# A change to a kernel

A Trainium2 kernel in raw Bass. Each change is traced through the code before it is run; then its result is given, and at the end why.

## The kernel

This version passes the check below. Parts that the changes do not touch are left out, as marked.

~~~python
from contextlib import ExitStack
import concourse.bass as bass
from concourse import mybir
F32 = mybir.dt.float32
BF16 = mybir.dt.bfloat16
I32 = mybir.dt.int32
ALU = mybir.AluOpType
ACT = mybir.ActivationFunctionType
AX_X = mybir.AxisListType.X
PE_ENGINE = mybir.EngineType.PE
P = 128
H = 32
PIECE = 125
BATCH = 25
U = 16
EPS = 1e-5
LOG_P = 7
def ceil_div(a, b):
    return -(-a // b)
def build(nc, x, src, dst, edge_attr, edge_type, W_in, b_in, W_h0, b_h0, W_h1, b_h1, W_out, b_out,
          Ws, Wa, weight, w_comp, out):
    N, D = x.shape
    E = src.shape[0]
    B, _, DO = weight.shape
    R = w_comp.shape[0]
    WINDOWS = ceil_div(N, P)
    LAST = N - (WINDOWS - 1) * P
    CHUNKS = E // P
    PAIRS = CHUNKS + WINDOWS - 1
    TRIPS = ceil_div(PAIRS, 2 * U)
    BLOCKS = ceil_div(2 * U * TRIPS, P)
    PAIR_COLS = BLOCKS * P
    PIECES = CHUNKS // PIECE
    GROUPS = ceil_div(WINDOWS, 4)
    ROW2 = DO + 1
    BANK = 512
    WB = BANK // H
    ACC_BANKS = ceil_div(WINDOWS, WB)
# ... lines 39 to 50 stand in the diff
        ctx.enter_context(nc.allow_non_contiguous_dma(reason="small tiles, node rows of 64 bytes"))
        def sb(name, shape, dt=F32):
            return ctx.enter_context(nc.sbuf_tensor(name, shape, dt))
# ... lines 54 to 69 stand in the diff
        vecs = sb("vecs", [P, 3, D])
        wcomp_t = sb("wcomp_t", [B, R])
        bases = sb("bases", [B, D, DO])
        wrel_rows = sb("wrel_rows", [R, D, DO])
        wrel = sb("wrel", [D, R * DO])
        pair_data = sb("pair_data", [P, 4, PAIR_COLS])
        idx1 = pair_data[:, 0, :].bitcast(I32)
        dst_rel = pair_data[:, 1, :]
        idx2 = pair_data[:, 2, :].bitcast(I32)
        e_edge = pair_data[:, 3, :]
        pair_w = sb("pair_w", [1, PAIR_COLS], I32)
        staged = sb("staged", [P, 2, U], I32)
        onehot = sb("onehot", [P, 2, U, P])
        rows1 = sb("rows1", [P, 2, U, H])
# ... lines 84 to 94 stand in the diff
        rnew = sb("rnew", [P, WINDOWS])
        stat = sb("stat", [P, WINDOWS])
        src_part = sb("src_part", [P, WINDOWS])
        dst_part = sb("dst_part", [P, WINDOWS])
        h_in = sb("h_in", [P, 2, D])
        h_t = sb("h_t", [D, 2, P])
        ybuf = sb("ybuf", [P, 2, R, ROW2])
        scratch = pair_data[:, :, :].rearrange("p a b -> p (a b)")
        used = [0]
        def carve(n, dt=F32):
            words = n if dt != BF16 else ceil_div(n, 2)
            v = scratch[:, used[0]:used[0] + words]
            used[0] += words
            assert used[0] <= 4 * PAIR_COLS
            return v if dt == F32 else v.bitcast(dt)
        attr = carve(2 * PIECE * D).rearrange("p (a k f) -> p a k f", a=2, k=PIECE)
        prod = carve(PIECE * D).rearrange("p (k f) -> p k f", k=PIECE)
        src_p = carve(2 * PIECE, I32).rearrange("p (a k) -> p a k", a=2)
        typ_p = carve(2 * PIECE, I32).rearrange("p (a k) -> p a k", a=2)
# ... lines 114 to 136 stand in the diff
        win_128 = sb("win_128", [P, BLOCKS])
        win_c = sb("win_c", [P, BLOCKS])
        win_t = sb("win_t", [BLOCKS, P], I32)
# ... lines 140 to 147 left out
        ps = ctx.enter_context(nc.psum_tensor("ps", [P, 8, BANK], F32))
        ps_flat = ps[:, :, :].rearrange("p b n -> p (b n)")
        acc = ps_flat[:, 0:WINDOWS * H].rearrange("p (w f) -> p w f", f=H)
        tally = ps[:, 7, 0:WINDOWS]
        s_const = sem("constants_made")
        s_iota = sem("iotas_made")
        s_w = sem("weights_loaded")
        s_bd_zero = sem("blockdiag_zeroed")
        s_bd = sem("blockdiag_loaded")
# ... lines 157 to 167 left out
        s_rec = [sem(f"records_made_{h}") for h in range(2)]
        s_rec_st = [sem(f"records_stored_{h}") for h in range(2)]
        s_hot = [sem(f"src_onehots_made_{h}") for h in range(2)]
        s_hot_used = [sem(f"src_onehots_used_{h}") for h in range(2)]
# ... lines 172 to 182 left out
        s_srt_oh = sem("sort_onehots_made")
        s_srt_ps = sem("sort_ranks_in_psum")
        s_srt_pos = sem("sort_places_ready")
# ... lines 186 to 194 stand in the diff
        s_wt = sem("pair_windows_copied")
        s_wt_st = sem("pair_windows_stored")
        s_wt_ld = sem("pair_windows_loaded")
# ... lines 198 to 204 left out
        s_feat = sem("features_ready")
        s_ft_ps = sem("features_turned")
        s_ft = sem("features_turned_copied")
        s_lin = sem("linear_in_psum")
        s_act = sem("group_of_table_made")
        s_tab = sem("node_table_stored")
        s_idx = [sem(f"indices_staged_{h}") for h in range(2)]
        s_rows = [[sem(f"rows_gathered_{l}_{h}") for h in range(2)] for l in range(5)]
        s_oh = [sem(f"dst_onehots_made_{h}") for h in range(2)]
        s_msg = [sem(f"messages_made_{h}") for h in range(2)]
        s_mm = [sem(f"rows_summed_{h}") for h in range(2)]
        s_acc = sem("sums_complete")
        s_norm = sem("first_norm_done")
        s_hin = sem("window_staged")
        s_ht_ps = sem("window_turned")
        s_ht = sem("window_turned_copied")
        s_y_ps = [[sem(f"relation_products_{k}_in_psum_{h}") for h in range(2)] for k in range(3)]
        s_ycp_a = [sem(f"relation_rows_copied_by_act_{h}") for h in range(2)]
        s_ycp_v = [sem(f"relation_rows_copied_by_dve_{h}") for h in range(2)]
        s_y_st = [sem(f"relation_rows_stored_{h}") for h in range(2)]
        s_begun = sem("gathers_begun")
        s_store = sem("stores_begun")
        s_fin = sem("result_ready")
        s_done = sem("result_stored")
        HALVES = (0, 1)
# ... lines 230 to 235 left out
        def pieces(eng, step):
            with eng.Fori(0, PIECES // 2) as i:
                for h in HALVES:
                    step(i, h, (i * 2 + h) * PIECE)
            step(PIECES // 2, 0, (PIECES - 1) * PIECE)
# ... lines 241 to 246 stand in the diff
            v_flat = weight.rearrange("b i o -> (b i o)").rearrange("(i b o) -> b i o", i=D, b=B)
            sp.dma_start(bases[:, :, :], v_flat).then_inc(s_w, 16)
            sp.dma_start(dst_all, dst_grid).then_inc(s_dst, 16)
            sp.wait_ge(s_x0, 1)
# ... lines 251 to 277 stand in the diff
            sp.wait_ge(s_wrel_sb, 1)
            sp.dma_start(wrel_dram.rearrange("(i r) o -> r i o", i=D), wrel_rows[:, :, :]).then_inc(s_wrel_st, 16)
# ... lines 280 to 318 stand in the diff
            sp.dma_start(out[0:FULL, :].rearrange("(w p) f -> p w f", p=P), x0[:, 0:WINDOWS - 1, :]
                         ).then_inc(s_done, 16)
            sp.dma_start(out[FULL:N, :], x0[0:LAST, WINDOWS - 1, :]).then_inc(s_done, 16)
            sp.wait_ge(s_done, 32)
        @block.gpsimd
        def _(pool):
            pool.iota(iota[:, :], [[1, P]], base=0, channel_multiplier=0,
                      allow_small_or_imprecise_dtypes=True).then_inc(s_iota, 1)
            pool.iota(pcol[:, :], [[0, 1]], base=0, channel_multiplier=1,
# ... lines 328 to 342 stand in the diff
                    pool.indirect_dma_start(rec_sorted, bass.IndirectOffsetOnAxis(ap=srt_pos_i[:, 0:1], axis=0),
                                            srt_rec[:, :], None).then_inc(s_srt_out, 16)
            pool.wait_ge(s_cidx, 1)
            rec_rows = rec.rearrange("(c e) f -> c (e f)", e=P)
            for b in range(BLOCKS):
                if b >= 2:
                    pool.wait_ge(s_turn, b - 1)
                pool.indirect_dma_start(gath[:, b % 2, :, :].rearrange("p e f -> p (e f)"), None, rec_rows,
                                        bass.IndirectOffsetOnAxis(ap=chunk_i[:, b:b + 1], axis=0)
                                        ).then_inc(s_gath[b % 2], 16)
            for l in range(5):
# ... lines 354 to 368 stand in the diff
                                                    bass.IndirectOffsetOnAxis(ap=staged[:, h, u:u + 1], axis=0)
                                                    ).then_inc(s_rows[l][h], 16)
        @block.vector
        def _(v):
            state = {"sem": s_dve, "base": 0, "n": 0, "sq": 0}
            def link(ins):
                state["n"] += 1
                ins.then_inc(state["sem"], 1)
                v.wait_ge(state["sem"], state["base"] + state["n"])
            def steps(i, n, c0):
                state["base"], state["n"] = i * n + c0, 0
            def after(c):
# ... lines 381 to 392 stand in the diff
            v.wait_ge(s_w, 64)
            v.tensor_copy(wa_wide[:, :, :], wide(wa_col[:, :, None], P)).then_inc(s_wide, 1)
            v.wait_ge(s_vec_ps, 1)
            v.tensor_copy(vecs[:, :, :].rearrange("p a f -> p (a f)"), ps[:, 0, 0:3 * D]).then_inc(s_vec, 1)
            v.wait_ge(s_vec, 1)
            v.wait_ge(s_wrel_ps, 1)
            v.tensor_copy(wrel_rows[:, :, :].rearrange("r i o -> r (i o)"), ps[0:R, 1, 0:D * DO]).then_inc(s_wrel_sb, 1)
            LINKS = 2
            v.wait_ge(s_dst, 48)
# ... lines 402 to 408 stand in the diff
                link(v.tensor_scalar(lo_hi[:, 1, :], src_p[:, h, :], LOG_P, None, ALU.logical_shift_right))
                v.tensor_copy(lo_b[:, 0:PIECE], lo_hi[:, 0, :])
                v.tensor_copy(hi_b[:, 0:PIECE], lo_hi[:, 1, :])
                v.tensor_reduce(rec_p[:, h, :, 3], prod, AX_X, ALU.add)
                link(v.scalar_tensor_tensor(out=rec_p[:, h, :, 0], in0=lo_hi[:, 0, :], scalar=float(WINDOWS),
                                            in1=lo_hi[:, 1, :], op0=ALU.mult, op1=ALU.add))
                v.scalar_tensor_tensor(out=rec_p[:, h, :, 2], in0=rec_p[:, h, :, 0], scalar=float(R),
                                       in1=typ_p[:, h, :], op0=ALU.mult, op1=ALU.add).then_inc(s_rec[h], 1)
# ... lines 417 to 428 stand in the diff
            link(v.tensor_scalar(win_all.bitcast(I32), dst_all, LOG_P, None, ALU.logical_shift_right))
            link(v.tensor_copy(win_f, win_all.bitcast(I32)))
            link(v.tensor_tensor(junk[:, 1:CHUNKS], win_f[:, 1:CHUNKS], win_f[:, 0:CHUNKS - 1], ALU.is_lt))
            link(v.tensor_reduce(small[:, 0:1], junk[:, 1:CHUNKS], AX_X, ALU.add))
            link(v.tensor_scalar(edge_pair[:, :], edge_pair[:, :], LOG_P, None, ALU.logical_shift_right))
            link(v.tensor_tensor(small[:, 1:2], edge_pair[:, 0:1], edge_pair[:, 1:2], ALU.is_gt))
            v.tensor_tensor(small[:, 2:3], small[:, 0:1], small[:, 1:2], ALU.add).then_inc(s_viol, 1)
            v.wait_ge(s_viol_ps, 1)
            v.tensor_scalar(small_i[:, 0:1], ps[:, 0, 0:1], 0.0, None, ALU.is_gt).then_inc(s_flag, 1)
            def rsqrt(dest, value):
                state["sq"] += 1
                value.then_inc(s_sq_in, 1)
                v.wait_ge(s_sq, state["sq"])
# ... lines 442 to 450 left out
            with v.If(unsorted):
                with v.Fori(0, WINDOWS) as w:
                    steps(w, 1, c0)
                    link(v.tensor_scalar(junk, win_f, iota[:, bass.ds(w, 1)], None, ALU.is_equal, ALU.add,
                                         accum_out=count[:, bass.ds(w, 1)]))
# ... lines 456 to 463 left out
                with v.Fori(0, CHUNKS) as k:
                    steps(k, SORT_LINKS, c1)
                    v.tensor_scalar(srt_oh[:, :], iota[:, 0:WINDOWS], win_f[:, bass.ds(k, 1)], None,
                                    ALU.is_equal).then_inc(s_srt_oh, 1)
                    v.wait_ge(s_srt_ps, k + 1)
                    link(v.tensor_tensor(srt_sum[:, :], ps[:, 0, 0:WINDOWS], carry[:, :], ALU.add))
                    link(v.tensor_tensor(srt_tmp[:, :], srt_sum[:, :], srt_oh[:, :], ALU.mult))
                    link(v.tensor_reduce(srt_pos[:, :], srt_tmp[:, :], AX_X, ALU.add))
                    link(v.tensor_tensor(carry[:, :], ps[:, 1, 0:WINDOWS], carry[:, :], ALU.add))
# ... lines 473 to 486 stand in the diff
            v.tensor_scalar(win_c[:, :], win_of[:, :], float(WINDOWS - 1), None, ALU.min).then_inc(s_winc, 1)
            v.wait_ge(s_winc, 1)
            v.wait_ge(s_wt_ps, 1)
            v.tensor_copy(win_t[:, :], ps[0:BLOCKS, 2, 0:P]).then_inc(s_wt, 1)
            def copy_turned(b):
                cols = slice(b * P, (b + 1) * P)
                v.wait_ge(s_turn, b + 1)
                v.tensor_copy(idx1[:, cols], ps[:, 3 + b % 2, 0:P])
                v.tensor_copy(dst_rel[:, cols], ps[:, 3 + b % 2, P:2 * P]).then_inc(s_out_v, 1)
            for b in range(BLOCKS):
                v.wait_ge(s_gath[b % 2], 16 * (b // 2 + 1))
                v.tensor_scalar(gath[:, b % 2, :, 1], gath[:, b % 2, :, 1], win_128[:, b:b + 1], None,
                                ALU.subtract).then_inc(s_rel, 1)
# ... lines 500 to 535 stand in the diff
                for k in range(ACC_BANKS):
                    w0, w1 = k * WB, min(WINDOWS, (k + 1) * WB)
                    last = v.tensor_tensor(feat[:, w0:w1, :], acc[:, w0:w1, :],
                                           rcv[:, w0:w1, None].to_broadcast((P, w1 - w0, H)), ALU.mult)
                if l < 3:
                    last.then_inc(s_feat, 1)
                else:
                    link(last)
            z, sq = feat[:, 0:WINDOWS, 0:D], table[:, 0:WINDOWS, 0:D]
            def layer_norm(dest):
                link(v.tensor_reduce(stat[:, :], z, AX_X, ALU.add))
                link(v.tensor_scalar(stat[:, :], stat[:, :], 1.0 / D, None, ALU.mult))
                link(v.tensor_tensor(z, z, wide(stat[:, :, None], D), ALU.subtract))
                link(v.tensor_tensor(sq, z, z, ALU.mult))
                link(v.tensor_reduce(stat[:, :], sq, AX_X, ALU.add))
# ... lines 551 to 560 stand in the diff
            last.then_inc(s_norm, 1)
# ... lines 562 to 586 stand in the diff
                    v.tensor_tensor(msg[:, h, :, 0:DO], rows2[:, h, :, 0:DO], wide(coef[:, h, :, None], DO),
                                    ALU.mult).then_inc(s_msg[h], 1)
            v.wait_ge(s_acc, 5)
            for k in range(ACC_BANKS):
                w0, w1 = k * WB, min(WINDOWS, (k + 1) * WB)
                last = v.tensor_tensor(z[:, w0:w1, :], acc[:, w0:w1, DO:2 * DO],
                                       dst_part[:, w0:w1, None].to_broadcast((P, w1 - w0, DO)), ALU.mult)
            link(last)
            for k in range(ACC_BANKS):
# ... lines 596 to 605 stand in the diff
            sqrt(1)
            for b in range(BLOCKS):
                act.wait_ge(s_turn, b + 1)
                cols = slice(b * P, (b + 1) * P)
# ... lines 610 to 640 stand in the diff
            last.then_inc(s_vec_ps, 1)
            pe.matmul(ps[0:R, 1, 0:D * DO], wcomp_t[:, :], bases[:, :, :].rearrange("b i o -> b (i o)"),
# ... lines 643 to 648 left out
            def piece(i, h, col):
                per = PIECE // BATCH
                for q in range(per):
# ... lines 652 to 658 stand in the diff
            add_zero(tally, False).then_inc(s_hist, 1)
            pe.wait_ge(s_viol, 1)
            pe.matmul(ps[:, 0, 0:1], ones[:, :], small[:, 2:3], start=True, stop=True).then_inc(s_viol_ps, 1)
            pe.wait_ge(s_flag, 1)
            unsorted = pe.value_load(small_i[0:1, 0:1], min_val=0, max_val=1)
            with pe.If(unsorted):
                pe.wait_ge(s_cnt, 1)
                pe.matmul(ps[:, 0, 0:WINDOWS], ones[:, :], count[:, :], start=True, stop=True).then_inc(s_cnt_ps, 1)
                with pe.Fori(0, CHUNKS) as k:
                    pe.wait_ge(s_srt_oh, k + 1)
# ... lines 669 to 674 stand in the diff
                pe.wait_ge(s_rel, b + 1)
                if b >= 2:
                    pe.wait_ge(s_out_a, b - 1)
                    pe.wait_ge(s_out_v, b - 1)
                for f in range(4):
                    bank, col = 3 + b % 2 + 2 * (f // 2), f % 2 * P
                    last = pe.transpose(ps[:, bank, col:col + P], gath[:, b % 2, :, f], ident[:, :])
                last.then_inc(s_turn, 1)
# ... lines 683 to 695 stand in the diff
                if l == 0:
                    add_zero(tally, True)
                with pe.Fori(0, TRIPS) as i:
                    for h in HALVES:
                        pe.wait_ge(s_oh[h], i + (l * TRIPS + 1))
                        made(i, h)
                        for u in range(0, U, 4):
# ... lines 703 to 706 left out
                            for k in range(4):
# ... lines 708 to 711 left out
                                last = pe.matmul(ps_flat[:, bass.ds(windows[k] * H, H)], hot, source[:, h, u + k, :],
                                                 start=False, stop=False, skip_group_check=True)
                        last.then_inc(s_mm[h], 1)
                if l == 0:
                    add_zero(tally, False)
                for k in range(ACC_BANKS):
                    last = add_zero(ps[:, k, :], False)
                last.then_inc(s_acc, 1)
# ... lines 720 to 757 stand in the diff
          "L0_gnn_W_h1": "W_h1", "L0_gnn_b_h1": "b_h1", "L0_gnn_W_out": "W_out", "L0_gnn_b_out": "b_out",
          "L1_gnn_Ws": "Ws", "L1_gnn_Wa": "Wa", "L1_gnn_weight": "weight", "L1_gnn_w_comp": "w_comp"}
# ... lines 760 to 774 left out
~~~

## The check

Each version is built for the chip and then run in the instruction-level simulator with its race detector on. The run must end, and the outputs must be finite and agree with the reference within bounds. A version can fail by a data race, a semaphore race, a deadlock, NaN or inf, wrong values, a read of memory that it has not written, or a refusal by the build. The simulator fills memory that was never written with NaN and refuses most reads of bytes that still belong to an earlier tile. The race detector takes semaphore waits and drains, with what follows from them, as order. Queue order serves between TensorE's matmuls and transposes, except in the row-tile case below; on another engine it does not order a compute instruction's write after an earlier compute instruction's read, whatever the distance. It also counts as data races, when nothing orders them, two engines on one PSUM bank and 32-partition quadrant, reads included; two matmuls from different row tiles of one tiling mode into one bank and quadrant; and two Pool instructions in which different Q7 cores both read or both write the same 16 partitions, the cores being counted from each operand's start partition. A wait on an engine's compute instruction covers its earlier compute instructions. Most reads of SBUF or PSUM bytes last written under another tensor's name are refused, padding included.

## Change 1, to the kernel above

~~~diff
--- before.py
+++ after.py
@@ -39,12 +39,12 @@
     CQ = 25
     CP = CHUNKS // CQ
     assert E == P * CHUNKS and CHUNKS == PIECE * PIECES and PIECES % 2 == 1 and CHUNKS == CP * CQ
-    assert D == DO == 16 and ACC_BANKS <= 7 and WINDOWS <= P and R * DO == 3 * 480 and WINDOWS % 2 == 0
+    assert 2 * U * (TRIPS + 1) <= PAIR_COLS and D == DO == 16 and ACC_BANKS <= 7 and WINDOWS <= P and R * DO == 3 * 480 and WINDOWS % 2 == 0
     tab1 = nc.dram_tensor("node_table", (P * WINDOWS, H), F32).ap()
     tab2 = nc.dram_tensor("node_relation_table", (P * WINDOWS * R, ROW2), F32).ap()
     rec = nc.dram_tensor("edge_records", (E, 4), F32).ap()
     rec_sorted = nc.dram_tensor("edge_records_sorted", (E, 4), F32).ap()
-    keys_dram = nc.dram_tensor("chunk_keys", (CHUNKS,), F32).ap()
+    first_dram = nc.dram_tensor("chunk_first_dst", (CHUNKS,), F32).ap()
     pairw_dram = nc.dram_tensor("pair_windows", (BLOCKS, P), I32).ap()
     wrel_dram = nc.dram_tensor("relation_weights", (D * R, DO), F32).ap()
     with ExitStack() as ctx:
@@ -54,16 +54,16 @@
         def sem(name):
             return ctx.enter_context(nc.semaphore(name))
         iota = sb("iota", [P, P])
-        iota_b = sb("iota_b", [P, P], BF16)
+        iota_b = sb("iota_b", [P, P, BATCH], BF16)
         pcol = sb("pcol", [P, 1])
         ident = sb("ident", [P, P])
         ones = sb("ones", [P, P])
         before = sb("before", [P, P])
         zero_row = sb("zero_row", [1, BANK])
         pair_no = sb("pair_no", [P, BLOCKS])
-        chunk_no = sb("chunk_no", [P, CQ])
+        win_start = sb("win_start", [P, 1])
         blockdiag = sb("blockdiag", [P, 4, P])
-        bias = sb("bias", [P, 4, 4, H])
+        bias = sb("bias", [P, 4, H])
         ws_sb = sb("ws_sb", [DO, D])
         wa_col = sb("wa_col", [DO, 3])
         wa_wide = sb("wa_wide", [DO, 3, P])
@@ -84,11 +84,11 @@
         rows2 = sb("rows2", [P, 2, U, ROW2])
         coef = sb("coef", [P, 2, U])
         msg = sb("msg", [P, 2, U, H])
-        x0 = sb("x0", [P, WINDOWS, D])
+        x0 = sb("x0", [P, WINDOWS + 1, D])
         feat = sb("feat", [P, 4 * GROUPS, H])
         table = sb("table", [P, 4 * GROUPS, H])
-        feat_t = sb("feat_t", [P, 2, P])
-        pre = sb("pre", [P, 4, H])
+        feat_t = sb("feat_t", [P, 2, BANK])
+        pre = sb("pre", [P, 2, WB, H])
         snd = sb("snd", [P, WINDOWS])
         rcv = sb("rcv", [P, WINDOWS])
         root = sb("root", [P, WINDOWS])
@@ -114,23 +114,26 @@
         lo_hi = carve(2 * PIECE, I32).rearrange("p (a k) -> p a k", a=2)
         lo_b = carve(PIECE + 1, BF16)
         hi_b = carve(PIECE + 1, BF16)
-        oh_lo = carve(2 * BATCH * P, BF16).rearrange("p (a k n) -> p a k n", a=2, k=BATCH)
+        oh_lo = carve(2 * BATCH * P, BF16).rearrange("p (a n k) -> p a n k", a=2, k=BATCH)
         oh_hi = ybuf[:, :, :, :].rearrange("p a r f -> p (a r f)")[:, 0:BATCH * WINDOWS].bitcast(BF16).rearrange(
-            "p (a k n) -> p a k n", a=2, k=BATCH)
+            "p (a n k) -> p a n k", a=2, k=BATCH)
         rec_p = table[:, :, :].rearrange("p w f -> p (w f)")[:, 0:2 * PIECE * 4].rearrange(
             "p (a k f) -> p a k f", a=2, k=PIECE)
         one_hots = onehot[:, :, :, :].rearrange("p a u n -> p (a u n)")
         dst_all = feat[:, :, :].rearrange("p w f -> p (w f)")[:, 0:CHUNKS].bitcast(I32)
-        keys = one_hots[:, 0:CHUNKS]
+        first_all = one_hots[:, 0:CHUNKS]
         win_all = scratch[:, 0:CHUNKS]
         win_f = scratch[:, CHUNKS:2 * CHUNKS]
         junk = scratch[:, 2 * CHUNKS:3 * CHUNKS]
+        start_le = scratch[:, 2 * CHUNKS:2 * CHUNKS + BLOCKS * (WINDOWS - 1)].rearrange("p (b w) -> p b w", b=BLOCKS)
         gath = sb("gath", [P, 2, P, 4])
         edge_pair = sb("edge_pair", [P, 2], I32)
         small = sb("small", [P, 8])
         small_i = sb("small_i", [P, 2], I32)
         first = sb("first", [P, CQ])
-        first_i = sb("first_i", [P, CQ], I32)
+        starts = sb("starts", [P, 1])
+        start_diag = sb("start_diag", [P, P])
+        start_row = sb("start_row", [P, WINDOWS])
         chunk_of = sb("chunk_of", [P, BLOCKS])
         chunk_i = sb("chunk_i", [P, BLOCKS], I32)
         win_of = sb("win_of", [P, BLOCKS])
@@ -186,9 +189,11 @@
         s_srt_out = sem("sort_records_scattered")
         s_srt_cp = sem("sorted_records_copied")
         s_first = sem("first_dst_loaded")
-        s_key = sem("chunk_keys_made")
-        s_key_st = sem("chunk_keys_stored")
-        s_key_ld = sem("chunk_keys_spread")
+        s_key_st = sem("first_dst_stored")
+        s_key_ld = sem("first_dst_spread")
+        s_diag = sem("window_starts_on_diagonal")
+        s_start_ps = sem("window_starts_spread")
+        s_le = sem("window_starts_compared")
         s_cidx = sem("pair_chunks_ready")
         s_winc = sem("pair_windows_ready")
         s_wt_ps = sem("pair_windows_turned")
@@ -241,6 +246,9 @@
         block = ctx.enter_context(nc.Block())
         @block.sync
         def _(sp):
+            for h in HALVES:
+                sp.sem_inc(s_rec_st[h], 16)
+                sp.sem_inc(s_y_st[h], 16)
             sp.dma_start(ws_sb[:, :], Ws).then_inc(s_w, 16)
             sp.dma_start(wa_col[:, :], Wa.rearrange("a (k o) -> o (a k)", o=DO)).then_inc(s_w, 16)
             sp.dma_start(wcomp_t[:, :], w_comp.rearrange("r b -> b r")).then_inc(s_w, 16)
@@ -251,27 +259,26 @@
             sp.dma_start(edge_pair[0:P - 1, 0:1], dst_grid[0:P - 1, CHUNKS - 1:CHUNKS]).then_inc(s_dst, 16)
             sp.dma_start(edge_pair[0:P - 1, 1:2], dst_grid[1:P, 0:1]).then_inc(s_dst, 16)
             def piece(i, h, col):
-                sp.wait_ge(s_rec[h], i)
+                sp.wait_ge(s_rec[h], i + 1)
                 sp.dma_start(src_p[:, h, :], src_grid[:, bass.ds(col, PIECE)]).then_inc(s_piece[h], 16)
                 sp.dma_start(typ_p[:, h, :], typ_grid[:, bass.ds(col, PIECE)]).then_inc(s_piece[h], 16)
                 sp.dma_start(attr[:, h, :, :], attr_grid[:, bass.ds(col, PIECE), :]).then_inc(s_piece[h], 16)
                 if h == 0:
                     return
                 for g in HALVES:
-                    sp.wait_ge(s_rec[g], i + 1)
+                    sp.wait_ge(s_rec[g], i + 2)
                     sp.sem_inc(s_store, 1)
                     sp.dma_start(rec_grid[:, bass.ds((i * 2 + g) * PIECE, PIECE), :],
                                  rec_p[:, g, :, :]).then_inc(s_rec_st[g], 16)
             pieces(sp, piece)
-            sp.wait_ge(s_rec[0], PIECES // 2 + 1)
+            sp.wait_ge(s_rec[0], PIECES // 2 + 2)
             sp.dma_start(rec_grid[:, (PIECES - 1) * PIECE:, :], rec_p[:, 0, :, :]).then_inc(s_rec_st[0], 16)
             for l, (w, b) in enumerate(((W_in, b_in), (W_h0, b_h0), (W_h1, b_h1), (W_out, b_out))):
                 k, n = w.shape
                 for q in range(4):
                     sp.wait_ge(s_bd_zero, 1)
                     sp.dma_start(blockdiag[H * q:H * q + k, l, H * q:H * q + n], w).then_inc(s_bd, 16)
-                    sp.dma_start(bias[:, l, q, 0:n],
-                                 b.rearrange("(a n) -> a n", a=1).to_broadcast((P, n))).then_inc(s_bd, 16)
+                sp.dma_start(bias[:, l, 0:n], b.rearrange("(a n) -> a n", a=1).to_broadcast((P, n))).then_inc(s_bd, 16)
             sp.dma_start(x0[:, 0:WINDOWS - 1, :],
                          x[0:FULL, :].rearrange("(w p) f -> p w f", p=P)).then_inc(s_x, 16)
             sp.dma_start(x0[0:LAST, WINDOWS - 1, :], x[FULL:N, :]).then_inc(s_x, 16)
@@ -280,39 +287,39 @@
             sp.wait_ge(s_wrel_st, 16)
             sp.dma_start(wrel[:, :].rearrange("i (r o) -> i r o", r=R),
                          wrel_dram.rearrange("(r i) o -> i r o", i=D)).then_inc(s_wrel, 16)
-            sp.wait_ge(s_rec_st[0], 16 * (PIECES // 2 + 1))
-            sp.wait_ge(s_rec_st[1], 16 * (PIECES // 2))
+            sp.wait_ge(s_rec_st[0], 16 * (PIECES // 2 + 2))
+            sp.wait_ge(s_rec_st[1], 16 * (PIECES // 2 + 1))
             sp.wait_ge(s_flag, 1)
             unsorted = sp.value_load(small_i[0:1, 0:1], min_val=0, max_val=1)
             with sp.If(unsorted):
                 with sp.Fori(0, CHUNKS) as k:
-                    sp.wait_ge(s_srt_out, k * 16)
+                    sp.wait_ge(s_srt_out, k * 16 + 16)
                     sp.dma_start(srt_rec[:, :], rec_grid[:, bass.ds(k, 1), :].rearrange("p k f -> p (k f)")
                                  ).then_inc(s_srt_in, 16)
-                sp.wait_ge(s_srt_out, 16 * CHUNKS)
+                sp.wait_ge(s_srt_out, 16 * CHUNKS + 16)
                 sp.dma_start(rec.rearrange("(p k) f -> p (k f)", p=P),
                              rec_sorted.rearrange("(p k) f -> p (k f)", p=P)).then_inc(s_srt_cp, 16)
                 sp.wait_ge(s_srt_cp, 16)
             sp.dma_start(first[0:CP, :], rec.rearrange("(p q r) f -> p q r f", q=CQ, r=P)[:, :, 0, 1]
                          ).then_inc(s_first, 16)
-            sp.wait_ge(s_key, 1)
-            sp.dma_start(keys_dram.rearrange("(p q) -> p q", q=CQ), first[0:CP, :]).then_inc(s_key_st, 16)
+            sp.wait_ge(s_first, 16)
+            sp.dma_start(first_dram.rearrange("(p q) -> p q", q=CQ), first[0:CP, :]).then_inc(s_key_st, 16)
             sp.wait_ge(s_key_st, 16)
-            sp.dma_start(keys, keys_dram.rearrange("(a c) -> a c", a=1).to_broadcast((P, CHUNKS))
+            sp.dma_start(first_all, first_dram.rearrange("(a c) -> a c", a=1).to_broadcast((P, CHUNKS))
                          ).then_inc(s_key_ld, 16)
             sp.wait_ge(s_wt, 1)
             sp.dma_start(pairw_dram, win_t[:, :]).then_inc(s_wt_st, 16)
             sp.wait_ge(s_wt_st, 16)
             sp.dma_start(pair_w[0:1, :], pairw_dram.rearrange("(a b) p -> a (b p)", a=1)).then_inc(s_wt_ld, 16)
             for l in range(4):
-                sp.wait_ge(s_act, GROUPS * (l + 1))
+                sp.wait_ge(s_act, ACC_BANKS * (l + 1))
                 sp.dma_start(tab1.rearrange("(p w) f -> p (w f)", p=P),
                              table[:, 0:WINDOWS, :].rearrange("p w f -> p (w f)")).then_inc(s_tab, 16)
             tab2_rows = tab2.rearrange("(p w r) f -> p w (r f)", p=P, w=WINDOWS)
             with sp.Fori(0, WINDOWS // 2) as i:
                 for h in HALVES:
-                    sp.wait_ge(s_ycp_a[h], i + 1)
-                    sp.wait_ge(s_ycp_v[h], i + 1)
+                    sp.wait_ge(s_ycp_a[h], i + 2)
+                    sp.wait_ge(s_ycp_v[h], i + 2)
                     sp.dma_start(tab2_rows[:, bass.ds(i * 2 + h, 1), :],
                                  ybuf[:, h, :, :].rearrange("p r f -> p (r f)")[:, None, :]).then_inc(s_y_st[h], 16)
             sp.wait_ge(s_fin, 1)
@@ -328,15 +335,16 @@
                       allow_small_or_imprecise_dtypes=True).then_inc(s_iota, 1)
             pool.iota(pair_no[:, :], [[P, BLOCKS]], base=0, channel_multiplier=1,
                       allow_small_or_imprecise_dtypes=True).then_inc(s_iota, 1)
-            pool.iota(chunk_no[:, :], [[1, CQ]], base=0, channel_multiplier=CQ,
+            pool.iota(win_start[:, :], [[0, 1]], base=0, channel_multiplier=P,
                       allow_small_or_imprecise_dtypes=True).then_inc(s_iota, 1)
             pool.memset(blockdiag[:, :, :], 0.0).then_inc(s_iota, 1)
-            pool.memset(bias[:, :, :, :], 0.0).then_inc(s_iota, 1)
+            pool.memset(bias[:, :, :], 0.0).then_inc(s_iota, 1)
             pool.wait_ge(s_iota, 6)
             pool.memset(zero_row[:, :], 0.0).then_inc(s_bd_zero, 1)
             pool.wait_ge(s_flag, 1)
             unsorted = pool.value_load(small_i[0:1, 0:1], min_val=0, max_val=1)
             with pool.If(unsorted):
+                pool.sem_inc(s_srt_out, 16)
                 with pool.Fori(0, CHUNKS) as k:
                     pool.wait_ge(s_srt_pos, k + 1)
                     pool.sem_inc(s_begun, 1)
@@ -354,15 +362,15 @@
                 rows, tab = (rows1, tab1) if l < 4 else (rows2, tab2)
                 with pool.Fori(0, TRIPS) as i:
                     for h in HALVES:
-                        pool.wait_ge(s_idx[h], i + (l * TRIPS + 1))
+                        pool.wait_ge(s_idx[h], i + (l * (TRIPS + 1) + 1))
                         if l < 4:
-                            pool.wait_ge(s_mm[h], i + l * TRIPS)
+                            pool.wait_ge(s_mm[h], i + (l * TRIPS + 1))
                             pool.wait_ge(s_tab, 16 * (l + 1))
                         else:
-                            pool.wait_ge(s_msg[h], i)
+                            pool.wait_ge(s_msg[h], i + 1)
                             if h == 0:
-                                pool.wait_ge(s_y_st[0], 16 * (WINDOWS // 2))
-                            pool.wait_ge(s_y_st[1], 16 * (WINDOWS // 2))
+                                pool.wait_ge(s_y_st[0], 16 * (WINDOWS // 2 + 1))
+                            pool.wait_ge(s_y_st[1], 16 * (WINDOWS // 2 + 1))
                         pool.sem_inc(s_begun, 1)
                         for u in range(U):
                             pool.indirect_dma_start(rows[:, h, u, :], None, tab,
@@ -381,12 +389,16 @@
                 state["base"], state["n"] = 0, c
             def wide(a, n):
                 return a.to_broadcast((a.shape[0], a.shape[1], n))
+            for h in HALVES:
+                v.sem_inc(s_rec[h], 1)
+                v.sem_inc(s_msg[h], 1)
+                v.sem_inc(s_ycp_v[h], 1)
             v.memset(ones[:, :], 1.0)
             v.memset(x0[:, :, :], 0.0)
             v.memset(edge_pair[:, :], 0).then_inc(s_x0, 1)
             v.wait_ge(s_x0, 1)
             v.wait_ge(s_iota, 6)
-            v.tensor_copy(iota_b[:, :], iota[:, :])
+            v.tensor_copy(iota_b[:, :, :], wide(iota[:, :, None], BATCH))
             v.tensor_scalar(ident[:, :], iota[:, :], pcol[:, 0:1], None, ALU.is_equal)
             v.tensor_scalar(before[:, :], iota[:, :], pcol[:, 0:1], None, ALU.is_gt).then_inc(s_const, 1)
             v.wait_ge(s_const, 1)
@@ -402,7 +414,7 @@
             def piece(i, h, col):
                 steps(i, 2 * LINKS, h * LINKS)
                 v.wait_ge(s_piece[h], i * 48 + 48)
-                v.wait_ge(s_rec_st[h], i * 16)
+                v.wait_ge(s_rec_st[h], i * 16 + 16)
                 v.tensor_scalar(lo_hi[:, 0, :], src_p[:, h, :], P - 1, None, ALU.bitwise_and)
                 v.tensor_copy(rec_p[:, h, :, 1], dst_all[:, bass.ds(col, PIECE)])
                 v.tensor_tensor(prod, attr[:, h, :, :], vecs[:, 1:2, :].to_broadcast((P, PIECE, D)), ALU.mult)
@@ -417,12 +429,13 @@
                 per = PIECE // BATCH
                 for q in range(per):
                     g = (h * per + q) % 2
-                    v.wait_ge(s_hot_used[g], i * per + (h * per + q) // 2)
+                    v.wait_ge(s_hot_used[g], i * per + ((h * per + q) // 2 + 1))
                     cols = slice(q * BATCH, (q + 1) * BATCH)
-                    v.tensor_tensor(oh_lo[:, g, :, :], iota_b[:, None, :].to_broadcast((P, BATCH, P)),
-                                    wide(lo_b[:, cols, None], P), ALU.is_equal)
-                    v.tensor_tensor(oh_hi[:, g, :, :], iota_b[:, None, 0:WINDOWS].to_broadcast((P, BATCH, WINDOWS)),
-                                    wide(hi_b[:, cols, None], WINDOWS), ALU.is_equal).then_inc(s_hot[g], 1)
+                    v.tensor_tensor(oh_lo[:, g, :, :], iota_b[:, :, :],
+                                    lo_b[:, None, cols].to_broadcast((P, P, BATCH)), ALU.is_equal)
+                    v.tensor_tensor(oh_hi[:, g, :, :], iota_b[:, 0:WINDOWS, :],
+                                    hi_b[:, None, cols].to_broadcast((P, WINDOWS, BATCH)), ALU.is_equal
+                                    ).then_inc(s_hot[g], 1)
             pieces(v, piece)
             after(PIECES * LINKS)
             v.wait_ge(s_hist, 1)
@@ -473,14 +486,19 @@
                     v.wait_ge(s_srt_in, k * 16 + 16)
                     v.tensor_copy(srt_pos_i[:, :], srt_pos[:, :]).then_inc(s_srt_pos, 1)
             state.update(sem=s_dve_b, base=0, n=0)
-            v.wait_ge(s_first, 16)
-            link(v.tensor_copy(first_i[0:CP, :], first[0:CP, :]))
-            link(v.tensor_scalar(first_i[0:CP, :], first_i[0:CP, :], LOG_P, None, ALU.logical_shift_right))
-            v.tensor_tensor(first[0:CP, :], first_i[0:CP, :], chunk_no[0:CP, :], ALU.add).then_inc(s_key, 1)
             v.wait_ge(s_key_ld, 16)
-            for b in range(BLOCKS):
-                link(v.tensor_scalar(junk[:, 1:CHUNKS], keys[:, 1:CHUNKS], pair_no[:, b:b + 1], None,
-                                     ALU.is_le, ALU.add, accum_out=chunk_of[:, b:b + 1]))
+            link(v.tensor_scalar(junk[:, 1:CHUNKS], first_all[:, 1:CHUNKS], win_start[:, 0:1], None,
+                                 ALU.is_lt, ALU.add, accum_out=starts[:, 0:1]))
+            link(v.tensor_tensor(starts[:, :], starts[:, :], pcol[:, :], ALU.add))
+            v.tensor_scalar(start_diag[:, :], ident[:, :], starts[:, 0:1], None, ALU.mult).then_inc(s_diag, 1)
+            v.wait_ge(s_start_ps, 1)
+            link(v.tensor_copy(start_row[:, :], ps[:, 1, 0:WINDOWS]))
+            v.tensor_tensor(start_le[:, :, :], start_row[:, None, 1:WINDOWS].to_broadcast((P, BLOCKS, WINDOWS - 1)),
+                            wide(pair_no[:, :, None], WINDOWS - 1), ALU.is_le).then_inc(s_le, 1)
+            v.wait_ge(s_le, 1)
+            link(v.tensor_reduce(win_of[:, :], start_le[:, :, :], AX_X, ALU.add))
+            link(v.tensor_tensor(chunk_of[:, :], pair_no[:, :], win_of[:, :], ALU.subtract))
+            link(v.tensor_scalar(chunk_of[:, :], chunk_of[:, :], float(CHUNKS - 1), None, ALU.min))
             v.tensor_copy(chunk_i[:, :], chunk_of[:, :]).then_inc(s_cidx, 1)
             link(v.tensor_tensor(win_of[:, :], pair_no[:, :], chunk_of[:, :], ALU.subtract))
             v.tensor_scalar(win_128[:, :], win_of[:, :], float(P), None, ALU.mult)
@@ -500,36 +518,41 @@
                 if b:
                     copy_turned(b - 1)
             copy_turned(BLOCKS - 1)
-            v.memset(feat[:, :, :], 0.0)
+            link(v.memset(feat[:, :, :], 0.0))
             v.wait_ge(s_x, 32)
-            v.wait_ge(s_bd, 16 * 32)
-            link(v.memset(pre[:, :, :], 0.0))
-            v.tensor_copy(feat[:, 0:WINDOWS, 0:D], x0[:, :, :]).then_inc(s_feat, 1)
-            flat = lambda t: t.rearrange("p w f -> p (w f)")
+            v.wait_ge(s_bd, 16 * 20)
+            v.tensor_copy(feat[:, 0:WINDOWS, 0:D], x0[:, 0:WINDOWS, :]).then_inc(s_feat, 1)
+            def stage(idx, i, h):
+                v.tensor_copy(staged[:, h, :], idx[:, bass.ds((i * 2 + h) * U, U)]).then_inc(s_idx[h], 1)
+            def first_indices(idx):
+                for h in HALVES:
+                    v.tensor_copy(staged[:, h, :], idx[:, h * U:(h + 1) * U]).then_inc(s_idx[h], 1)
+            def mark_dst(i, h, l):
+                v.wait_ge(s_mm[h], i + (l * TRIPS + 1))
+                v.tensor_tensor(onehot[:, h, :, :], iota[:, None, :].to_broadcast((P, U, P)),
+                                wide(dst_rel[:, bass.ds((i * 2 + h) * U, U)][:, :, None], P), ALU.is_equal
+                                ).then_inc(s_oh[h], 1)
             for l in range(4):
-                for g in range(GROUPS):
-                    n = min(4, WINDOWS - 4 * g)
-                    v.wait_ge(s_lin, l * GROUPS + g + 1)
-                    link(v.tensor_tensor(flat(pre[:, :, :]), ps[:, 2 + g % 2, 0:P], flat(bias[:, l, :, :]), ALU.add))
-                    if g == 0 and l:
+                for k in range(ACC_BANKS):
+                    w0, w1 = k * WB, min(WINDOWS, (k + 1) * WB)
+                    n = w1 - w0
+                    v.wait_ge(s_lin, l * ACC_BANKS + k + 1)
+                    link(v.tensor_tensor(pre[:, k % 2, 0:n, :], ps[:, 2 + k % 2, 0:n * H].rearrange("p (w f) -> p w f", f=H),
+                                         bias[:, l:l + 1, :].to_broadcast((P, n, H)), ALU.add))
+                    if k == 0 and l:
                         v.wait_ge(s_tab, 16 * l)
-                    scale = snd[:, 4 * g:4 * g + n, None].to_broadcast((P, n, H))
+                    scale = wide(snd[:, w0:w1, None], H)
                     if l < 3:
-                        v.scalar_tensor_tensor(out=table[:, 4 * g:4 * g + n, :], in0=pre[:, 0:n, :], scalar=0.0,
+                        v.scalar_tensor_tensor(out=table[:, w0:w1, :], in0=pre[:, k % 2, 0:n, :], scalar=0.0,
                                                in1=scale, op0=ALU.max, op1=ALU.mult).then_inc(s_act, 1)
                     else:
-                        v.tensor_tensor(table[:, 4 * g:4 * g + n, :], pre[:, 0:n, :], scale, ALU.mult
-                                        ).then_inc(s_act, 1)
-                    v.wait_ge(s_act, l * GROUPS + g + 1)
+                        v.tensor_tensor(table[:, w0:w1, :], pre[:, k % 2, 0:n, :], scale, ALU.mult).then_inc(s_act, 1)
+                first_indices(idx1)
                 with v.Fori(0, TRIPS) as i:
                     for h in HALVES:
-                        at = (i * 2 + h) * U
-                        v.wait_ge(s_rows[l][h], i * (16 * U))
-                        v.tensor_copy(staged[:, h, :], idx1[:, bass.ds(at, U)]).then_inc(s_idx[h], 1)
-                        v.wait_ge(s_mm[h], i + l * TRIPS)
-                        v.tensor_tensor(onehot[:, h, :, :], iota[:, None, :].to_broadcast((P, U, P)),
-                                        wide(dst_rel[:, bass.ds(at, U)][:, :, None], P), ALU.is_equal
-                                        ).then_inc(s_oh[h], 1)
+                        mark_dst(i, h, l)
+                        v.wait_ge(s_rows[l][h], i * (16 * U) + 16 * U)
+                        stage(idx1, i + 1, h)
                 v.wait_ge(s_acc, l + 1)
                 if l == 0:
                     rsqrt(rcv[:, :], v.tensor_scalar(stat[:, :], tally, 1.0, None, ALU.max))
@@ -551,10 +574,10 @@
                 rsqrt(stat[:, :], v.tensor_scalar(stat[:, :], stat[:, :], 1.0 / D, EPS, ALU.mult, ALU.add))
                 return v.tensor_tensor(dest, z, wide(stat[:, :, None], D), ALU.mult)
             v.wait_ge(s_tab, 16 * 4)
-            link(v.tensor_tensor(z, z, x0[:, :, :], ALU.add))
-            link(layer_norm(x0[:, :, :]))
+            link(v.tensor_tensor(z, z, x0[:, 0:WINDOWS, :], ALU.add))
+            link(layer_norm(x0[:, 0:WINDOWS, :]))
             for k, part in ((0, src_part), (2, dst_part)):
-                link(v.tensor_tensor(sq, x0[:, :, :], vecs[:, k:k + 1, :].to_broadcast((P, WINDOWS, D)), ALU.mult))
+                link(v.tensor_tensor(sq, x0[:, 0:WINDOWS, :], vecs[:, k:k + 1, :].to_broadcast((P, WINDOWS, D)), ALU.mult))
                 last = v.tensor_reduce(part[:, :], sq, AX_X, ALU.add)
                 if k == 0:
                     link(last)
@@ -562,25 +585,21 @@
             third = R // 3
             with v.Fori(0, WINDOWS // 2) as i:
                 for h in HALVES:
-                    v.wait_ge(s_y_st[h], i * 16)
+                    v.wait_ge(s_y_st[h], i * 16 + 16)
                     v.tensor_copy(ybuf[:, h, :, DO:ROW2],
                                   src_part[:, bass.ds(i * 2 + h, 1)][:, :, None].to_broadcast((P, R, 1)))
                     for k in (1, 2):
-                        v.wait_ge(s_y_ps[k][h], i + 1)
+                        v.wait_ge(s_y_ps[k][h], i + k)
                         last = v.tensor_copy(ybuf[:, h, k * third:(k + 1) * third, 0:DO],
                                              ps[:, 2 + 3 * h + k, 0:480].rearrange("p (r o) -> p r o", o=DO))
                     last.then_inc(s_ycp_v[h], 1)
+            first_indices(idx2)
             with v.Fori(0, TRIPS) as i:
                 for h in HALVES:
-                    at = (i * 2 + h) * U
-                    v.wait_ge(s_rows[4][h], i * (16 * U))
-                    v.tensor_copy(staged[:, h, :], idx2[:, bass.ds(at, U)]).then_inc(s_idx[h], 1)
-                    v.wait_ge(s_mm[h], i + 4 * TRIPS)
-                    v.tensor_tensor(onehot[:, h, :, :], iota[:, None, :].to_broadcast((P, U, P)),
-                                    wide(dst_rel[:, bass.ds(at, U)][:, :, None], P), ALU.is_equal
-                                    ).then_inc(s_oh[h], 1)
+                    mark_dst(i, h, 4)
                     v.wait_ge(s_rows[4][h], i * (16 * U) + 16 * U)
-                    v.tensor_tensor(coef[:, h, :], rows2[:, h, :, DO], e_edge[:, bass.ds(at, U)], ALU.add
+                    stage(idx2, i + 1, h)
+                    v.tensor_tensor(coef[:, h, :], rows2[:, h, :, DO], e_edge[:, bass.ds((i * 2 + h) * U, U)], ALU.add
                                     ).then_inc(s_coef, 1)
                     v.tensor_copy(msg[:, h, :, DO:2 * DO], rows2[:, h, :, 0:DO])
                     v.wait_ge(s_coef, i * 2 + h + 1)
@@ -596,10 +615,12 @@
                 w0, w1 = k * WB, min(WINDOWS, (k + 1) * WB)
                 last = v.tensor_tensor(z[:, w0:w1, :], acc[:, w0:w1, 0:DO], z[:, w0:w1, :], ALU.add)
             link(last)
-            link(v.tensor_tensor(z, z, x0[:, :, :], ALU.add))
-            layer_norm(x0[:, :, :]).then_inc(s_fin, 1)
+            link(v.tensor_tensor(z, z, x0[:, 0:WINDOWS, :], ALU.add))
+            layer_norm(x0[:, 0:WINDOWS, :]).then_inc(s_fin, 1)
         @block.scalar
         def _(act):
+            for h in HALVES:
+                act.sem_inc(s_ycp_a[h], 1)
             def sqrt(n):
                 act.wait_ge(s_sq_in, n)
                 act.activation(root[:, :], stat[:, :], ACT.Sqrt).then_inc(s_sq, 1)
@@ -610,31 +631,38 @@
                 act.copy(idx2[:, cols], ps[:, 5 + b % 2, 0:P])
                 act.copy(e_edge[:, cols], ps[:, 5 + b % 2, P:2 * P]).then_inc(s_out_a, 1)
             for l in range(4):
-                for g in range(GROUPS):
-                    act.wait_ge(s_ft_ps, l * GROUPS + g + 1)
-                    if g >= 2:
-                        act.wait_ge(s_lin, l * GROUPS + g - 1)
-                    act.copy(feat_t[:, g % 2, :], ps[:, g % 2, 0:P]).then_inc(s_ft, 1)
+                for k in range(ACC_BANKS):
+                    n = min(4, GROUPS - 4 * k) * P
+                    act.wait_ge(s_ft_ps, l * ACC_BANKS + k + 1)
+                    if k >= 2:
+                        act.wait_ge(s_lin, l * ACC_BANKS + k - 1)
+                    act.copy(feat_t[:, k % 2, 0:n], ps[:, k % 2, 0:n]).then_inc(s_ft, 1)
                 if l == 0:
                     sqrt(2)
             sqrt(3)
             third = R // 3
+            def stage_window(n, h):
+                act.copy(h_in[:, h, :], x0[:, bass.ds(n, 1), :].rearrange("p w f -> p (w f)")).then_inc(s_hin, 1)
             act.wait_ge(s_norm, 1)
+            act.copy(h_in[:, 0, :], x0[:, 0, :]).then_inc(s_hin, 1)
             with act.Fori(0, WINDOWS // 2) as i:
                 for h in HALVES:
                     n = i * 2 + h
-                    act.wait_ge(s_ht_ps, n)
-                    act.copy(h_in[:, h, :], x0[:, bass.ds(n, 1), :].rearrange("p w f -> p (w f)")).then_inc(s_hin, 1)
                     act.wait_ge(s_ht_ps, n + 1)
-                    act.wait_ge(s_y_ps[2][h], i)
+                    act.wait_ge(s_y_ps[2][h], i + 1)
                     act.copy(h_t[:, h, :], ps[0:D, h, 0:P]).then_inc(s_ht, 1)
-                    act.wait_ge(s_y_st[h], i * 16)
+                    stage_window(n + 1, 1 - h)
+                    act.wait_ge(s_y_st[h], i * 16 + 16)
                     act.wait_ge(s_y_ps[0][h], i + 1)
                     act.copy(ybuf[:, h, 0:third, 0:DO], ps[:, 2 + 3 * h, 0:480].rearrange("p (r o) -> p r o", o=DO)
                              ).then_inc(s_ycp_a[h], 1)
             sqrt(4)
         @block.tensor
         def _(pe):
+            for h in HALVES:
+                pe.sem_inc(s_hot_used[h], 1)
+                pe.sem_inc(s_mm[h], 1)
+                pe.sem_inc(s_y_ps[2][h], 1)
             pe.wait_ge(s_wide, 1)
             for k in range(3):
                 last = pe.matmul(ps[:, 0, k * D:(k + 1) * D], wa_wide[:, k, :], ws_sb[:, :], start=True, stop=True)
@@ -652,7 +680,7 @@
                     g = (h * per + q) % 2
                     pe.wait_ge(s_hot[g], i * per + (h * per + q) // 2 + 1)
                     for k in range(BATCH):
-                        last = pe.matmul(tally, oh_lo[:, g, k, :], oh_hi[:, g, k, :], start=False, stop=False,
+                        last = pe.matmul(tally, oh_lo[:, g, :, k], oh_hi[:, g, :, k], start=False, stop=False,
                                          skip_group_check=True)
                     last.then_inc(s_hot_used[g], 1)
             pieces(pe, piece)
@@ -669,6 +697,9 @@
                     pe.matmul(ps[:, 0, 0:WINDOWS], before[:, :], srt_oh[:, :], start=True, stop=True)
                     pe.matmul(ps[:, 1, 0:WINDOWS], ones[:, :], srt_oh[:, :], start=True, stop=True
                               ).then_inc(s_srt_ps, 1)
+            pe.wait_ge(s_diag, 1)
+            pe.matmul(ps[:, 1, 0:WINDOWS], ones[:, :], start_diag[:, 0:WINDOWS], start=True, stop=True
+                      ).then_inc(s_start_ps, 1)
             pe.wait_ge(s_winc, 1)
             pe.transpose(ps[0:BLOCKS, 2, 0:P], win_c[:, :], ident[:, :]).then_inc(s_wt_ps, 1)
             for b in range(BLOCKS):
@@ -683,13 +714,16 @@
             pe.wait_ge(s_out_a, BLOCKS)
             pe.wait_ge(s_out_v, BLOCKS)
             pe.wait_ge(s_wt_ld, 16)
-            def linear(l, g):
-                n = l * GROUPS + g
+            def linear(l, k):
+                n = l * ACC_BANKS + k
                 pe.wait_ge(s_ft, n + 1)
-                if g >= 2:
+                if k >= 2:
                     pe.wait_ge(s_act, n - 1)
-                pe.matmul(ps[:, 2 + g % 2, 0:P], feat_t[:, g % 2, :], blockdiag[:, l, :],
-                          start=True, stop=True).then_inc(s_lin, 1)
+                for q in range(min(4, GROUPS - 4 * k)):
+                    cols = slice(q * P, (q + 1) * P)
+                    last = pe.matmul(ps[:, 2 + k % 2, cols], feat_t[:, k % 2, cols], blockdiag[:, l, :],
+                                     start=True, stop=True)
+                last.then_inc(s_lin, 1)
             def sum_rows(l, source, made):
                 for k in range(ACC_BANKS):
                     add_zero(ps[:, k, :], True)
@@ -720,38 +754,46 @@
             for l in range(4):
                 pe.wait_ge(s_feat, l + 1)
                 if l == 0:
-                    pe.wait_ge(s_bd, 16 * 32)
-                for g in range(GROUPS):
-                    n = l * GROUPS + g
-                    if g >= 2:
-                        pe.wait_ge(s_ft, n - 1)
-                    pe.transpose(ps[:, g % 2, 0:P], feat[:, 4 * g:4 * g + 4, :].rearrange("p w f -> p (w f)"),
-                                 ident[:, :]).then_inc(s_ft_ps, 1)
-                    if g:
-                        linear(l, g - 1)
-                linear(l, GROUPS - 1)
-                pe.wait_ge(s_act, GROUPS * (l + 1))
+                    pe.wait_ge(s_bd, 16 * 20)
+                for k in range(ACC_BANKS):
+                    if k >= 2:
+                        pe.wait_ge(s_ft, l * ACC_BANKS + k - 1)
+                    for q in range(min(4, GROUPS - 4 * k)):
+                        w = 16 * k + 4 * q
+                        last = pe.transpose(ps[:, k % 2, q * P:(q + 1) * P],
+                                            feat[:, w:w + 4, :].rearrange("p w f -> p (w f)"), ident[:, :])
+                    last.then_inc(s_ft_ps, 1)
+                    if k:
+                        linear(l, k - 1)
+                linear(l, ACC_BANKS - 1)
+                pe.wait_ge(s_act, ACC_BANKS * (l + 1))
                 def landed(i, h, l=l):
                     pe.wait_ge(s_rows[l][h], i * (16 * U) + 16 * U)
                 sum_rows(l, rows1, landed)
             pe.wait_ge(s_norm, 1)
             pe.wait_ge(s_wrel, 16)
+            pe.wait_ge(s_hin, 1)
+            pe.transpose(ps[0:D, 0, 0:P], h_in[:, 0, :], ident[:, :]).then_inc(s_ht_ps, 1)
             with pe.Fori(0, WINDOWS // 2) as i:
                 for h in HALVES:
                     n = i * 2 + h
-                    pe.wait_ge(s_hin, n + 1)
-                    pe.transpose(ps[0:D, h, 0:P], h_in[:, h, :], ident[:, :]).then_inc(s_ht_ps, 1)
+                    def product(k):
+                        last = pe.matmul(ps[:, 2 + 3 * h + k, 0:480], h_t[:, h, :], wrel[:, k * 480:(k + 1) * 480],
+                                         start=True, stop=True)
+                        last.then_inc(s_y_ps[k][h], 1)
                     pe.wait_ge(s_ht, n + 1)
-                    pe.wait_ge(s_ycp_a[h], i)
-                    pe.wait_ge(s_ycp_v[h], i)
-                    for k in range(3):
-                        pe.matmul(ps[:, 2 + 3 * h + k, 0:480], h_t[:, h, :], wrel[:, k * 480:(k + 1) * 480],
-                                  start=True, stop=True).then_inc(s_y_ps[k][h], 1)
+                    pe.wait_ge(s_ycp_a[h], i + 1)
+                    pe.wait_ge(s_ycp_v[h], i + 1)
+                    product(0)
+                    pe.wait_ge(s_hin, n + 2)
+                    pe.transpose(ps[0:D, 1 - h, 0:P], h_in[:, 1 - h, :], ident[:, :]).then_inc(s_ht_ps, 1)
+                    product(1)
+                    product(2)
             for h in HALVES:
-                pe.wait_ge(s_ycp_a[h], WINDOWS // 2)
-                pe.wait_ge(s_ycp_v[h], WINDOWS // 2)
+                pe.wait_ge(s_ycp_a[h], WINDOWS // 2 + 1)
+                pe.wait_ge(s_ycp_v[h], WINDOWS // 2 + 1)
             def ready(i, h):
-                pe.wait_ge(s_msg[h], i + 1)
+                pe.wait_ge(s_msg[h], i + 2)
             sum_rows(4, msg, ready)
 _NAMES = {"src": "src", "dst": "dst", "x": "x", "edge_attr_16": "edge_attr", "edge_type_90": "edge_type",
           "L0_gnn_W_in": "W_in", "L0_gnn_b_in": "b_in", "L0_gnn_W_h0": "W_h0", "L0_gnn_b_h0": "b_h0",
~~~

### Trace

1. The hunks in order.
 - The assert gains `2 * U * (TRIPS + 1) <= PAIR_COLS`. `keys_dram` becomes `first_dram`.
 - `iota_b`, `bias`, `x0`, `feat_t` and `pre` are reshaped. `win_start`, `starts`, `start_diag`, `start_row` and the view `start_le` are new.
 - `oh_lo` and `oh_hi` go from (k n) to (n k) order.
 - Eight semaphore families get an initial increment, and their waits rise by one unit. That covers `s_rec_st`, `s_y_st`, `s_rec`, `s_msg`, `s_ycp_v`, `s_ycp_a`, `s_hot_used` and `s_mm`, plus `s_y_ps[2]` and `s_srt_out`.
 - Pair chunks come from window starts, through a matmul into bank 1.
 - The linear layers run per bank of 16 windows.
 - Indices are staged one trip ahead. Relation windows are staged and turned one ahead.

2. Sizes. `CP` must fit 128 partitions, so CHUNKS <= 3200. The carved scratch of about 10,000 words needs PAIR_COLS of at least about 2,520. A fitting case is CHUNKS = 3125 with 98 windows: PAIRS 3222, TRIPS 101, BLOCKS 26, PAIR_COLS 3328. The assert then reads 3264 <= 3328. The true sizes come from inputs left out. `start_le` needs 26*97 = 2522 words from word 6250, inside 13312. SBUF grows by about 12 KiB and the nameable tensors total near 175 KiB, well below the usable 208 KiB that the Trainium skill (SBUF) gives.

3. Can an initial increment let a wait pass early or never?
 - `s_rec[h]`: sp loads trip i at i+1 and stores at i+2. Vector waits `s_rec_st[h]` at 16i+16. Trip 0 passes on the initial 16, trip 1 needs one store, and the last step (i=12, h=0) needs 208 = 16+12*16. The final sp waits are 16*14 and 16*13, against 1+13 and 1+12 increments.
 - `s_hot_used[g]`: five uses per i for each g, waits raised by 1 over an initial 1.
 - `s_srt_out`: 16 before the loop, final 16*CHUNKS+16.
 - `s_y_st`: 1+49 = 50 units, waited as WINDOWS//2+1.
 Real increments on each of these follow a wait that the initial one satisfied, so no other increment can meet the first wait.

4. Window starts. `starts[w]` = (number of chunks c>=1 whose first dst < 128w) + w. Does this give the old path? If first[c+1] equals exactly 128w, that chunk is not counted, so pair (c,w) comes before (c+1,w), as when keys[c+1]=w+c+1 is compared with `is_le`. Beyond the end, win_of tops at WINDOWS-1, the chunk is clamped to CHUNKS-1 and win_of is recomputed as pair minus chunk, past the last window. dst_rel is then negative and matches nothing. In the sort branch only window order holds, and first<128w depends on the window alone. The values agree.

5. Order of that block. `junk` and its accumulator are linked, then `starts` is linked, then `s_diag`. PE waits `s_diag`, writes bank 1, and Vector waits `s_start_ps`. Earlier bank 1 readers precede `s_viol` or are linked. `start_le` reuses `junk` words after links. It overlaps idx2 words, which ACT writes after `s_turn`, itself after `s_rel` from Vector, later than the linked reduce. `win_start` keeps the iota count at 6. `first` is stored after `s_first`, and `first_all` is read after `s_key_ld`.

6. Histogram. `iota_b[:, n, k]` = n is compared with lo_b[k], and PE reads `oh_lo[:, g, :, k]` at a 25-element step. A strided free dimension is an ordinary element step. `iota_b` is covered by the `s_const` wait. Values below 128 are exact in bf16.

7. Linear layers with ACC_BANKS 7 and GROUPS 25. k=0 has four transposes and four matmuls over 512 columns, one bank. k=6 has one, 128 columns, feat rows 96..99, of which 64 columns are read. PE waits `s_ft` at 7l+k-1 before reusing bank k%2, ACT waits `s_lin` at 7l+k-1 before reusing `feat_t`, and PE waits `s_act` at n-1 before reusing bank 2+k%2. The four start=True matmuls clear bits only, and nothing accumulates.

8. `pre[:, k % 2]` is rewritten at k+2 and the `s_act` wait is gone. Is the table op's read ordered before that write? The link on k+1's pre write is issued after table op k, and a wait on an engine's compute instruction covers its earlier compute instructions. Across layers, later waits cover it. The removed `pre` memset leaves nothing unread-before-written, since only 0:n is used. `bias` waits behind `s_bd_zero`; DMA count 4*(4+1)=20 matches both waits.

9. Index staging. Each layer increments `s_idx[h]` TRIPS+1 times, and Pool waits i+l*(TRIPS+1)+1. `stage(i+1)` overwrites `staged[h]` after `s_rows[l][h]` >= 256(i+1), when trip i's gathers are complete. The last stage reads up to column 3264, within written columns. Its unused values are rewritten by `first_indices`, with linked Vector work between. For layer 0, the linked feat memset covers the idx1 and dst_rel copies.

10. Could this hang? Vector in (i,h) waits for rows (i,h). Pool needs the index staged in trip i-1, `s_mm` for i-1, and the table store; PE can finish i-1 because its one-hots and rows exist. In layer 4 Pool needs `s_msg` >= i+1 in place of `s_mm`, given after trip i-1, which protects rows2 though staging comes earlier than the coefficient reads. PE waits i+2. No cycle appears.

11. Relation loop. ACT stages window 0, and PE turns it into bank 0. For n, ACT waits `s_ht_ps` n+1, copies h_t, and stages n+1 into `h_in[1-h]`, whose reader n-1 is covered. PE waits `s_ht` n+1, runs product 0, waits `s_hin` n+2 and turns into bank 1-h, last read by ACT's copy n-1, already covered. Products use banks 2-4 or 5-7 after both copies at i+1. Vector's `i + k` gives i+1 and i+2, matching the extra increment on `s_y_ps[2]`. At n=97 the stage reads `x0[:, 98, :]`, in bounds and zeroed by Vector's memset; the surplus transpose into bank 0 is followed on PE by `add_zero(..., True)`.

12. Weighing. No fault was found. The riskiest new accesses are the slot reuse of `pre`, closed by `link` on the next bank's write, and the look-ahead stage into `staged[:, h, :]`, closed by the wait on `i * (16 * U) + 16 * U`. Residual doubt lies in the unseen lines and the exact input sizes. A pass is forecast.

Verdict before the run: it passes the check (chance of passing: 87 in 100).

### Result

The version passed the check.

## Why change 1 passed

A near version failed with a data race:

~~~text
RaceCondition: Single-core race (core 0)
WRITE(feat) without proper synchronization with prior op WRITE(feat) which is DVE instruction #590, but this WRITE is only synchronized with DVE instructions through #585.
Prior Instruction I-1386 : DVE Memset out=[dt.float32@feat_set:[[3200, 128], [1, 3200]]] mode=Const constant=0 
Current Instruction I-1389 : DVE TensorCopy wait:S[blockdiag_loaded]>=320 out=[dt.float32@feat_set:[[3200, 128], [32, 98], [1, 16]]] in=[dt.float32@x0_set:[[1584, 128], [1, 1568]]]  update:S[features_ready]++1
~~~

From that version to this one:

~~~diff
--- before.py
+++ after.py
@@ -519,5 +519,5 @@
                     copy_turned(b - 1)
             copy_turned(BLOCKS - 1)
-            v.memset(feat[:, :, :], 0.0)
+            link(v.memset(feat[:, :, :], 0.0))
             v.wait_ge(s_x, 32)
             v.wait_ge(s_bd, 16 * 20)
~~~

The easiest thing to break was the order of two Vector writes to `feat`. The memset covers all 3200 words per partition, and `v.tensor_copy(feat[:, 0:WINDOWS, 0:D], x0[:, 0:WINDOWS, :])` then rewrites 98 rows of 16 words.

In the kernel before the change, the memset was bare. The following `link(v.memset(pre[:, :, :], 0.0))` waited on a later Vector instruction and so covered it. The change deletes that line and puts the wait on the memset itself: `link(v.memset(feat[:, :, :], 0.0))`. The link increments the Vector semaphore and waits for it before the copy.

The near version has the bare memset and no `pre` memset. Its message names exactly this pair: I-1386, the memset, is DVE instruction #590, while I-1389, the copy, is synchronized only through #585. The waits left between them, `v.wait_ge(s_x, 32)` and `v.wait_ge(s_bd, 16 * 20)`, count DMA completions; the message shows that they do not cover the memset.

The deciding rule is that overlapping writes on Vector need a wait or an explicit drain covering the first. It comes from the message and the check's text; that a wait on an engine's compute instruction covers its earlier compute instructions comes from the check's text.

On a chip. No chip run of this version is shown, and a pass in the simulator leaves that open.

The trace in hindsight. The forecast was right. No single step closed the pair that the near run exposes. Step 8 noted the removed `pre` memset only for unwritten bytes and did not ask what its link had ordered. Step 9 cited "the linked feat memset", but for the idx1 and dst_rel copies, not for the copy from `x0` into `feat`. Step 12 ranked `pre` reuse and `staged` look-ahead as riskiest, and omitted this pair.

Step 2 assumed sizes that were not printed; the near message confirms 98 windows, 100 rows of `feat` (3200/32) and 99 rows of `x0` (1584/16), while CHUNKS = 3125 stays inferred. The pass settles, for the simulator and the paths that it executed, the doubts about space, initial increments and hangs.

To carry over. When a change deletes an instruction that carried a completion wait, list every earlier same-engine write which that wait also covered. On Vector, check that an overlapping later write still has such a wait, since DMA waits in between may not supply it, as `s_x` and `s_bd` here do not.
